# A change to a kernel

A Trainium2 kernel in raw Bass. Each change is traced through the code before it is run; then its result is given, and at the end why.

## The inputs

From the reference program:

~~~python
kernel_name = 'mk_hybrid_d1_jaxref_r4_891d67'
~~~

The reference program's inputs, by name, type and shape:

~~~text
L0_attn_a_x: float32 [8, 512, 256]
L0_attn_a_w_qkv: float32 [256, 3072]
L0_attn_a_w_out: float32 [1024, 256]
L0_attn_a_b_out: float32 [256]
L0_attn_b_w_aq: float32 [256, 8, 128]
L0_attn_b_w_ak: float32 [256, 8, 128]
L0_attn_b_w_av: float32 [256, 8, 128]
L0_attn_b_w_ao: float32 [8, 128, 256]
L0_ffn_norm_w: float32 [256]
L0_ffn_gate_w: float32 [8, 256]
L0_ffn_gate_b: float32 [8]
L0_ffn_mlp1_w: float32 [8, 512, 256]
L0_ffn_mlp1_b: float32 [8, 512]
L0_ffn_mlp2_w: float32 [8, 256, 256]
L0_ffn_mlp2_b: float32 [8, 256]
~~~

## The kernel

This version passes the check below. Parts that the changes do not touch are left out, as marked.

~~~python
from contextlib import ExitStack
import numpy as np
import concourse.bass as bass
from concourse import mybir
F32 = mybir.dt.float32
F32R = mybir.dt.float32r
I32 = mybir.dt.int32
U32 = mybir.dt.uint32
ALU = mybir.AluOpType
ACT = mybir.ActivationFunctionType
AX = mybir.AxisListType.X
NB, N, D = 8, 512, 256
TT = N // 128
NT = NB * TT
NU = NB * 8
E, HID = 8, 256
NS = 2 * NT + E - 1
NSP = 72
# ... lines 19 to 25 left out
K1, L1 = 6, 40
L2 = NS - L1
SLOPES = [2.0 ** (-0.5 * (i + 1)) for i in range(16)]
C_ID, C_TRI, C_P, C_TOK, C_I8, C_EB, C_B8, C_UP, C_IOTA = 0, 128, 256, 257, 321, 329, 330, 338, 354
C_PAD = C_IOTA + L1
# ... lines 31 to 39 left out
def program(nc, T):
# ... lines 41 to 45 left out
    with ctx:
        def sb(name, shape, dt=F32, c=ctx):
            return c.enter_context(nc.sbuf_tensor(name, shape, dt))
        bank = [ctx.enter_context(nc.psum_tensor(f"bank{i}", [128, 512], F32)) for i in range(8)]
        hD = [dram(f"hD{i}", [NT * 128, D]) for i in range(2)]
        rD = [dram(f"rD{i}", [NT * 128, D]) for i in range(2)]
        yD = [dram(f"yD{i}", [PLACES + 512, D]) for i in range(2)]
# ... lines 53 to 63 left out
        bout = sb("bout", [128, D])
# ... lines 65 to 70 left out
        WO = sb("WO", [128, 8, D])
# ... lines 72 to 77 left out
        etab = sb("etab", [1, NSP], I32)
# ... lines 79 to 90 left out
        ef = sb("ef", [128, L1])
        on = sb("on", [128, NSP], F32R)
        ra = sb("ra", [128, L1])
        Sel = sb("Sel", [128, 2, L1])
        ls = sb("ls", [128, 2, L1])
        pl = sb("pl", [128, 2, L1])
# ... lines 97 to 114 left out
        d_sc, d_z, r_cn, r_tab, r_et, r_sel = (sem(n) for n in ("d_sc", "d_z", "r_cn", "r_tab", "r_et", "r_sel"))
        d_id, r_val, r_st, r_ls = (sem(n) for n in ("d_id", "r_val", "r_st", "r_ls"))
        d_g, f_x = [sem(f"d_g{i}") for i in range(4)], sem("f_x")
# ... lines 118 to 120 left out
        class Phase:
            def __init__(self, s, nx):
# ... lines 123 to 125 left out
                self.a_xT, self.a_q, self.a_exp, self.a_pt = (sem(n + s) for n in ("a_xT", "a_q", "a_exp", "a_pt"))
# ... lines 127 to 139 left out
        def gate_buffers(b):
            return (b("st", [128, 2, TT, 6]), b("mv", [128, 2, TT, 2]), b("ve", [128, 2, TT]),
                    b("rstd", [128, 2, TT]), b("hh", [128, TT, D]), b("ss", [128, TT]),
                    b("r2", [128, TT]), b("lg", [128, TT, E]), b("v8", [128, TT, E]), b("i8", [128, TT, E], U32),
                    b("if8", [128, TT, E]), b("dv", [128, TT]))
        def top_two(e, q, piece, bt, lg, v8, i8, if8, dv):
            g0 = bt * TT
# ... lines 147 to 170 left out
            else:
                e.wait_ge(q.a_ev, bt + 1)
                e.tensor_scalar(w1[:, g0:g0 + TT], dv[:], 1.0, None, ALU.add).then_inc(q.v_w, 1)
                e.wait_ge(q.v_w, 3 * bt + 1)
                e.reciprocal(w1[:, g0:g0 + TT], w1[:, g0:g0 + TT]).then_inc(q.v_w, 1)
                e.wait_ge(q.v_w, 3 * bt + 2)
                e.tensor_tensor(w2[:, g0:g0 + TT], w1[:, g0:g0 + TT], dv[:], ALU.mult).then_inc(q.v_w, 1)
# ... lines 178 to 217 left out
        def put_ids(e, ph, bt, n):
# ... lines 219 to 227 left out
            e.indirect_dma_start(slotD[ph], bass.IndirectOffsetOnAxis(ap=dI[:, t, j:j + 1], axis=0), cst[:, col:col + 1],
                                 None).then_inc(d_sc, 16)
        Gs = []
        def gather(e, ph, q, a):
# ... lines 232 to 235 left out
            if a == L1:
                e.wait_ge(r_ls, 4 * ph + 4)
                e.wait_ge(q.d_h, 16 * NB)
            if a > 3:
                e.wait_ge(f_x, NS * ph + a - 3)
            rows = hD[ph][0:K1 * N] if a < L1 else hD[ph]
            e.indirect_dma_start(Gs[ph][:, a % 4], None, rows, bass.IndirectOffsetOnAxis(
# ... lines 243 to 255 left out
        def listing(e, ph, k, piece):
            b, n, off = steps(ph, k), (L1, L2)[k], (0, L1)[k]
# ... lines 258 to 298 left out
            elif piece in (7, 8):
                e.wait_ge(r_tab, b + 7 + k)
                if piece == 7 + k:
                    e.tensor_scalar(on[:, off:off + n], ef[:, 0:n], float(E - 1), cst[:, C_EB:C_EB + 1], ALU.min, ALU.is_equal)
                    e.tensor_scalar(etab[:, off:off + n], ef[0:1, 0:n], float(E - 1), None, ALU.min).then_inc(r_et, 1)
# ... lines 304 to 321 left out
            elif piece == 12:
                e.tensor_scalar(Sz[:, 1:E + 1], S8[:, 0:E], float(L1), None, ALU.min)
# ... lines 324 to 336 left out
        def pick(e, ph, k):
            n = (L1, L2)[k]
# ... lines 339 to 343 left out
        def places(e, ph, k, piece):
            n, off, b = (L1, L2)[k], (0, L1)[k], 4 * (2 * ph + k)
# ... lines 346 to 362 left out
        def attention_a():
# ... lines 364 to 370 left out
            with c:
# ... lines 372 to 384 left out
                q.spare = nc.sbuf_base + 2 * TT * D * 4
                X = b("X", [128, 3, TT, D])
                xn = b("xn", [128, TT, D])
# ... lines 388 to 394 left out
                def x_bank(bt, kc):
                    return bank[6] if bt or kc else bank[7]
# ... lines 397 to 410 left out
                def tensor(e):
                    def turn4(src, kc, out, o=bank[7]):
                        for t in range(TT):
                            i = e.transpose(o[:, t * 128:(t + 1) * 128], src[:, t, kc * 128:(kc + 1) * 128], ident)
                        i.then_inc(out, 1)
                    def xpose(bt, kc):
# ... lines 417 to 419 left out
                        turn4(xn, kc, q.m_x, x_bank(bt, kc))
# ... lines 421 to 491 left out
                    def turn_p(h, part):
# ... lines 493 to 496 left out
                        if n > 1:
                            e.wait_ge(q.a_pt, n - 1)
# ... lines 499 to 505 left out
                    def attend(u):
                        g = u // 4
                        e.wait_ge(q.a_pt, 6 * u + 6)
# ... lines 509 to 575 left out
                    for u in range(NU):
                        bt, p = divmod(u, 8)
                        nx = bt + 1 < NB
                        for hl in range(2):
                            h = 2 * u + hl
                            if h + 2 < 2 * NU:
# ... lines 582 to 591 left out
                            if u + 2 + hl < NU:
# ... lines 593 to 622 left out
                def scalar(e):
                    def split(n):
# ... lines 625 to 630 left out
                        e.copy(Wh[:, kc, cs], OT[:, n % 8]).then_inc(a_whi, 1)
                    def x_high(bt, kc):
# ... lines 633 to 636 left out
                        e.copy(xTh[:, bt % 2, kc], x_bank(bt, kc)[:]).then_inc(q.a_xT, 1)
                    def high(u, j):
# ... lines 639 to 643 left out
                        for hl in range(2):
                            own = slice(64 * hl, 64 * hl + 64)
                            e.copy((QS, KS)[j][own, u % 2, hl], bank[j][own, :]).then_inc(q.a_q, 1)
# ... lines 647 to 656 left out
                    def copy_p(h, part):
# ... lines 658 to 663 left out
                        e.copy(PT[:, h % 2, PTO[cs[0]]:PTO[cs[0]] + w], bank[4 + n % 2][:, 0:w]).then_inc(q.a_pt, 1)
                    def heads(u):
# ... lines 666 to 670 left out
                        e.copy(OT[:, u % 8], bank[6][:]).then_inc(q.a_o, 1)
                    def gate_high(bt, kc):
# ... lines 673 to 677 left out
                        e.copy(hT[:, kc], bank[7][:]).then_inc(q.a_hT, 1)
# ... lines 679 to 696 left out
                    e.copy(bh[:], stage[:, 0, 0:48]).then_inc(a_bh, 1)
# ... lines 698 to 700 left out
                    for u in range(NU):
                        bt, p = divmod(u, 8)
                        nx = bt + 1 < NB
                        for hl in range(2):
# ... lines 705 to 712 left out
                            if h + 2 < 2 * NU:
                                exps(h + 2)
                            if u + 2 + hl < NU:
# ... lines 716 to 722 left out
                def vector(e):
# ... lines 724 to 751 left out
                    def gate_in(bt, half):
# ... lines 753 to 759 left out
                        for t in (2 * half, 2 * half + 1):
                            i = e.tensor_scalar(hh[:, t, 1:D], X[:, bt % 3, t, 1:D], mvs[:, 1, t, 0:1], r2[:, t:t + 1],
# ... lines 762 to 764 left out
                    def x_low(bt, kc):
                        e.wait_ge(q.a_xT, turned(bt, kc))
                        e.tensor_tensor(xTl[:, bt % 2, kc], x_bank(bt, kc)[:], xTh[:, bt % 2, kc].bitcast(F32),
# ... lines 768 to 911 left out
                    for u in range(NU):
                        bt, p = divmod(u, 8)
                        nx = bt + 1 < NB
                        for hl in range(2):
                            h = 2 * u + hl
                            n = h + 2
                            if n < 2 * NU:
# ... lines 919 to 927 left out
                            if u + 2 < NU:
# ... lines 929 to 947 left out
                def gpsimd(e):
# ... lines 949 to 1003 left out
                    for u in range(NU):
                        bt, p = divmod(u, 8)
                        scale(2 * u + 1)
                        if u == NU - 1:
# ... lines 1008 to 1034 left out
                def sync(e):
# ... lines 1036 to 1098 left out
                    e.wait_ge(q.m_qk, 2 * NU)
# ... lines 1100 to 1102 left out
        def attention_b(experts_finals, q_a, places_0):
# ... lines 1104 to 1111 left out
            with c:
                Qh, Ql, Kh, Kl = (b(f"q{i}", [128, 2, 512], F32R) for i in range(4))
                tab = b("tab", [128, 3, 512])
                xn = b("xn", [128, TT, D])
# ... lines 1116 to 1120 left out
                yg = b("yg", [128, 4, 2, D])
                V = b("V", [128, 2, TT, 512])
                PT = b("PT", [128, 2, WIDE])
                xl = b("xl", [128, TT, D])
# ... lines 1125 to 1127 left out
                q.spare = nc.sbuf_base + 2 * TT * D * 4
                X = b("X", [128, 3, TT, D])
# ... lines 1130 to 1177 left out
                def tensor(e):
                    def turn4(src, kc, out, o=bank[7]):
                        for t in range(TT):
                            i = e.transpose(o[:, t * 128:(t + 1) * 128], src[:, t, kc * 128:(kc + 1) * 128], ident)
# ... lines 1182 to 1274 left out
                    def turn_p(u, part):
# ... lines 1276 to 1279 left out
                        if n > 1:
                            e.wait_ge(q.a_pt, n - 1)
# ... lines 1282 to 1290 left out
                    def attend(u):
                        g = u // 4
                        e.wait_ge(q.a_pt, 3 * u + 3)
# ... lines 1294 to 1348 left out
                    for u in range(NU):
                        bt, p = divmod(u, 8)
                        nx = bt + 1 < NB
                        if u + 1 < NU:
# ... lines 1353 to 1377 left out
                        if u + 3 < NU:
# ... lines 1379 to 1397 left out
                def scalar(e):
                    def x_high(bt, kc):
# ... lines 1400 to 1403 left out
                        e.copy(xTh[:, kc], bank[7 - 7 * kc][:]).then_inc(q.a_xT, 1)
                    def high(u):
                        for j, H in enumerate((Qh, Kh)):
# ... lines 1407 to 1409 left out
                            e.copy(H[:, u % 2], rf[:, j]).then_inc(q.a_q, 1)
                    def v_copy(g, t):
# ... lines 1412 to 1414 left out
                        e.copy(V[:, g % 2, t], v_bank(g, t)[:]).then_inc(a_v, 1)
# ... lines 1416 to 1433 left out
                    def copy_p(u, part):
# ... lines 1435 to 1440 left out
                        e.copy(PT[:, u % 2, PTO[cs[0]]:PTO[cs[0]] + w], bank[4 + n % 2][:, 0:w]).then_inc(q.a_pt, 1)
                    def heads(u):
# ... lines 1443 to 1445 left out
                        e.copy(OT[:, u % 8], bank[6][:]).then_inc(q.a_o, 1)
                    def gate_in(bt):
# ... lines 1448 to 1452 left out
                        else:
                            e.copy(hh[:, :, 0:1], ones[:, 0:TT].rearrange("p (t a) -> p t a", a=1))
                        for t in range(TT):
                            i = e.activation(hh[:, t, 1:D], xl[:, t, 1:D], ACT.Copy, scale=r2[:, t:t + 1])
                        i.then_inc(q.h_in, 1)
                    def gate_high(bt, kc):
# ... lines 1459 to 1461 left out
                        e.copy(hT[:, kc], bank[7][:]).then_inc(q.a_hT, 1)
# ... lines 1463 to 1484 left out
                    for u in range(NU):
# ... lines 1486 to 1494 left out
                        if u + 2 < NU:
# ... lines 1496 to 1498 left out
                        v = u + 3 < NU and (u + 3) % 4 == 0
                        if v:
                            v_copy((u + 3) // 4, 0)
                        if u + 1 < NU:
# ... lines 1503 to 1505 left out
                        if u + 1 < NU:
# ... lines 1507 to 1510 left out
                        if u + 1 < NU:
# ... lines 1512 to 1524 left out
                def vector(e):
# ... lines 1526 to 1652 left out
                    for u in range(NU):
                        bt, p = divmod(u, 8)
                        nx = bt + 1 < NB
                        if u + 1 < NU:
# ... lines 1657 to 1665 left out
                        if u + 1 < NU and (v or u + 3 >= NU):
                            invert(u + 1)
                        if u + 3 < NU:
# ... lines 1669 to 1677 left out
                def gpsimd(e):
# ... lines 1679 to 1727 left out
                    for u in range(NU):
                        bt, p = divmod(u, 8)
                        if u + 2 < NU:
# ... lines 1731 to 1738 left out
                        if u + 3 < NU:
# ... lines 1740 to 1743 left out
                        if u == NU - 1:
# ... lines 1745 to 1774 left out
                def sync(e):
# ... lines 1776 to 1785 left out
                    e.wait_ge(q_a.p_xs, NB)
                    e.wait_ge(q_a.d_r, 16 * NB)
                    for bt in range(3):
                        fetch_x(e, bt)
                    for k in range(4):
                        e.wait_ge(experts_finals[-4 + k][0], 16 * ((LA + 3 - k) // 4))
                    e.wait_ge(q_a.d_h, 16 * NB)
                    fetch(e, 0)
                    e.wait_ge(experts_finals[0][0], NS)
                    e.dma_start(tab[:], T["tab"][1]).then_inc(d_tab, 16)
                    experts_over(e)
                    for s, n in experts_finals[-4:]:
                        e.wait_ge(s, n)
                    fetch(e, 1)
                    fetch(e, 2)
                    for bt in range(1, NB):
                        if bt == NB - 1:
                            fetch_ids(e, 1, 0)
                        if bt + 2 < NB:
                            fetch(e, bt + 2)
                        if bt < NB - 1:
                            store(bt - 1)
                        else:
                            store_h(bt - 1)
                        if bt + 2 < NB:
                            fetch_x(e, bt + 2)
                    return store, store_r
            return (tensor, scalar, vector, gpsimd, sync), q, (first_turn, first_sum, first_normal, first_deviation)
        d_br = sem("d_br")
        d_y = [sem(f"d_y{i}") for i in range(4)]
        a_fx, v_fx, f_up, v_gl, a_sg, v_ac = (
            sem(n) for n in ("a_fx", "v_fx", "f_up", "v_gl", "a_sg", "v_ac"))
        f_a, a_at, f_dn, a_y = (sem(n) for n in ("f_a", "a_at", "f_dn", "a_y"))
        d_end, a_fin, v_fin, d_xr = (sem(n) for n in ("d_end", "a_fin", "v_fin", "d_xr"))
        def experts(ph, q):
            c = ExitStack()
            last = ph == 1
            T0 = ph * NS
            BL = NB - 1
            def b(name, shape, dt=F32):
                return sb(f"{name}f_{ph}", shape, dt, c)
            with c:
                def weights():
                    return b("W1l", [128, E, 2, 512], F32R), b("W2", [128, E, 2, D])
                if not last:
                    W1l, W2 = weights()
                    W1h = W1A
                    reach(PB + 80 * 1024, "gap_6", c)
                XTh = b("XTh", [128, 2, 2, 128], F32R)
                XTl = b("XTl", [128, 2, 2, 128], F32R)
                gl, li, sg, ac = (b(n, [128, 3, HID]) for n in ("gl", "li", "sg", "ac"))
                AT = b("AT", [128, 2, 2, 128])
                Y = b("Y", [128, 4, D])
                BR = b("BR", [128, D], F32R)
                if last:
                    reach(PB + 36 * 1024, "gap_2", c)
                    W1h = b("W1h", [128, E, 2, 512], F32R)
                    reach(PB + 72 * 1024, "gap_3", c)
                    xr = b("xr", [128, NB, TT, D])
                    reach(R2, "gap_4", c)
                    W1l, W2 = weights()
                    free = b("room", [128, 2048])
                    places_0 = None
                else:
                    assert nc.sbuf_base <= R2
                    Wh, Wl = WhB, WlB
                    reach(R2 + 60 * 1024, "gap_8", c)
                    y012, xn0 = b("y012", [128, 3, 2, D]), b("xn0", [128, D])
                reach(q.spare, f"gap_7{ph}", c)
                G = b("G", [128, 4, D])
                Gs.append(G)
                if not last:
                    y3, xn123 = b("y3", [128, 2, D]), b("xn123", [128, 3, D])
                    assert nc.sbuf_base <= R2 + 76 * 1024
                    places_0 = ([y012[:, t] for t in range(3)] + [y3[:]], [xn0[:]] + [xn123[:, t] for t in range(3)])
                if last:
                    free2 = b("rooms", [128, 2, 2048])
                    wide = W1h[:].bitcast(F32).rearrange("p x k n -> p (x k n)")
                    three = [free[:], free2[:, 0], free2[:, 1]]
                    rooms = three + three + [wide[:, 0:2048], wide[:, 2048:4096]]
# ... lines 1866 to 1900 stand in the diff
                            e.matmul(o[:], XTh[:, k, kc], wh, start=kc == 0, stop=False)
                            e.matmul(o[:], XTh[:, k, kc], wl, start=False, stop=False)
# ... lines 1903 to 1912 stand in the diff
                    def down(a):
                        k, o = a % 2, bank[4 + a % 2][:, 0:D]
                        if a == 0:
                            e.wait_ge(d_w2, (16, 112)[ph])
                            e.wait_ge(q.a_pt, (6, 3)[ph] * NU)
                            e.wait_ge(d_br, 32 * ph + 32)
# ... lines 1919 to 1933 stand in the diff
                    outproj(BL, 0)
                    up(2)
# ... lines 1936 to 1941 stand in the diff
                            up(a + 3)
                        if a + 1 < NS:
                            flip_a(a + 1)
                        if a == NS - 1 and not last:
                            e.wait_ge(v_gl, 3 * (NS - 2) + 2)
                            begin[0](e)
                        down(a)
                        if a == 0:
                            outproj(BL, 1)
                        elif a == 7:
                            gate_turn(BL, 0)
                        elif a == 8:
                            gate_turn(BL, 1)
                        elif a == 9:
                            gate_logits(BL)
                        elif a == 14:
                            e.wait_ge(q.v_lg, NB)
                            rank(e, ph, BL)
                        elif a == 17:
                            e.wait_ge(r_op, 2 * (NB * ph + NB) - 1)
                            tally(e, ph, 1)
                        elif a == 31:
                            pick(e, ph, 1)
                def scalar(e, late):
# ... lines 1966 to 1972 stand in the diff
                        e.copy(XTh[:, k], src).then_inc(a_fx, 1)
                    def gate(a):
                        e.wait_ge(v_gl, 3 * (T0 + a) + 1)
                        if a > 2:
                            e.wait_ge(v_ac, T0 + a - 2)
# ... lines 1978 to 1984 stand in the diff
                        e.copy(AT[:, k], src).then_inc(a_at, 1)
                    def y_copy(a):
                        e.wait_ge(f_dn, T0 + a + 1)
                        if a > 3:
                            e.wait_ge(d_y[a % 4], 16 * (ph * ((NS + 3 - a % 4) // 4) + a // 4))
                        e.copy(Y[:, a % 4], bank[4 + a % 2][:, 0:D]).then_inc(a_y, 1)
                    def split(n):
                        cn, kc = SPLIT[n]
                        cs = slice(cn * 512, (cn + 1) * 512)
                        if n == 0:
                            e.wait_ge(q.m_o, NU)
                            e.wait_ge(q.m_y, 2 * NB)
                        e.wait_ge(d_st[n % 2], 16 * (n // 2) + 48)
                        e.copy(Wh[:, kc, cs], stage[:, n % 2]).then_inc(a_whi, 1)
                    def weigh(bt, t):
                        g = bt * TT + t
                        if t == 0:
                            e.wait_ge(d_st[bt], STAGED[bt] + 32)
                        y1 = rooms[bt][:, 1, t]
                        e.activation(y1, y1, ACT.Copy, scale=w2[:, g:g + 1]).then_inc(a_fin, 1)
                    scores_over(e)
                    x_high(0)
                    x_high(1)
                    gate(0)
                    gate(1)
                    x_high(2)
                    gate(2)
# ... lines 2012 to 2024 stand in the diff
                            gate_in(BL)
                        elif a == 7:
                            gate_high(BL, 0)
                        elif a == 8:
                            gate_high(BL, 1)
                        elif a == 12:
                            ratio(BL)
                        if last and a in DONE_AT:
                            n = DONE_AT.index(a)
# ... lines 2034 to 2039 stand in the diff
                                weigh(bt, t)
                def vector(e, late, begin=None):
# ... lines 2042 to 2048 stand in the diff
                        k, o = a % 3, up_bank(a)
                        g0 = 3 * (T0 + a)
                        e.wait_ge(f_up, T0 + a + 1)
                        e.tensor_scalar(gl[:, k], o[:, 0:HID], LIMIT, None, ALU.min).then_inc(v_gl, 1)
# ... lines 2053 to 2058 stand in the diff
                            e.wait_ge(f_a, T0 + a - 2)
                        e.tensor_tensor(ac[:, k], li[:, k], sg[:, k], ALU.mult).then_inc(v_ac, 1)
                    def split(n):
                        cn, kc = SPLIT[n]
                        cs = slice(cn * 512, (cn + 1) * 512)
                        e.wait_ge(a_whi, 12 + n + 1)
                        e.tensor_tensor(Wl[:, kc, cs], stage[:, n % 2], Wh[:, kc, cs].bitcast(F32),
                                        ALU.subtract).then_inc(v_wlo, 1)
                    def behind(a):
                        if a == 0:
                            residual(BL, 1)
                        elif a == 1:
                            for t in range(TT):
                                stats(1, BL, t)
                            gather_stats(1, BL)
                        elif a == 3:
                            for t in range(TT):
                                normal(1, BL, t)
                        elif a == 4 and not last:
                            gate_in(BL, 0)
                            gate_in(BL, 1)
                        elif a in (9, 10, 11, 12):
                            top_two(e, q, a - 9, BL, *top)
                        elif a == 13:
                            route(e, q, ph, BL, 0)
                        elif a == 14:
                            top_two(e, q, 4, BL, *top)
                            route(e, q, ph, BL, 1)
                        elif a == 15:
                            route(e, q, ph, BL, 2)
                        elif a == 16:
                            route(e, q, ph, BL, 3)
                            route(e, q, ph, BL, 4)
                        elif 18 <= a < 18 + LIST_PIECES[1] // 2:
                            listing(e, ph, 1, 2 * (a - 18))
                            listing(e, ph, 1, 2 * (a - 18) + 1)
                        elif a in (32, 33):
                            for piece in range(3):
                                places(e, ph, 1, 3 * (a - 32) + piece)
                    def finish(bt, t):
                        g = bt * TT + t
                        if t == 0:
                            e.wait_ge(d_xr, 16 * NB)
                            e.wait_ge(d_st[bt], STAGED[bt] + 32)
                        e.scalar_tensor_tensor(xr[:, bt, t], rooms[bt][:, 0, t], w1[:, g:g + 1], xr[:, bt, t], ALU.mult,
                                               ALU.add).then_inc(v_fin, 1)
                    def finish_second(bt):
                        e.wait_ge(v_fin, 5 * bt + 4)
                        e.wait_ge(a_fin, TT * bt + TT)
                        e.tensor_tensor(xr[:, bt], xr[:, bt], rooms[bt][:, 1], ALU.add).then_inc(v_fin, 1)
                    scores_over(e)
                    e.memset(BR[:].bitcast(F32), 0.0).then_inc(v_set, 1)
# ... lines 2111 to 2129 stand in the diff
                            begin[2](e, 2 * (a - 68))
                            begin[2](e, 2 * (a - 68) + 1)
                        if last and a in DONE_AT:
                            n = DONE_AT.index(a)
                            if n % 3 < 2:
                                finish(n // 3, 2 * (n % 3))
                                finish(n // 3, 2 * (n % 3) + 1)
                            else:
                                finish_second(n // 3)
                    if last:
                        for bt in range(len(DONE_AT) // 3, NB):
                            for t in range(TT):
                                finish(bt, t)
                            finish_second(bt)
                def gpsimd(e, late, begin=None):
                    deviation, mean_square, residual = late
                    def scatter(a):
                        e.wait_ge(a_y, T0 + a + 1)
                        e.indirect_dma_start(yD[ph], bass.IndirectOffsetOnAxis(ap=place[:, a:a + 1], axis=0), Y[:, a % 4],
                                             None).then_inc(d_y[a % 4], 16)
                    scores_over(e)
                    for n in range(4):
                        put_ids(e, ph, BL - 1, n)
                    gather(e, ph, q, 4)
                    gather(e, ph, q, 5)
                    gather(e, ph, q, 6)
                    for n in range(4, 8):
                        put_ids(e, ph, BL - 1, n)
                    for a in range(NS):
                        if a + 7 < NS:
                            gather(e, ph, q, a + 7)
                        if 16 <= a < 28 and a % 3 != 0:
                            put_ids(e, ph, BL, (a - 16) - (a - 16 + 1) // 3)
                        if a == 2:
                            deviation(1, BL)
# ... lines 2165 to 2173 stand in the diff
                def sync(e, late):
                    store, store_r = late
                    def flat(w):
                        return w.bitcast(F32).rearrange("p x k n -> p x (k n)")
                    if not last:
                        e.dma_start(flat(W1l[:]), w1lD).then_inc(d_w, 16)
                        e.dma_start(flat(W1h[:, W1_STAY:E]), w1hD[:, W1_STAY:E]).then_inc(d_w, 16)
                        e.dma_start(W2[:], T["w2"]).then_inc(d_w2, 16)
                    else:
                        e.wait_ge(q.m_v, 8 * NB)
                        e.dma_start(flat(W1l[:, 2:6:3]), w1lD[:, 2:6:3]).then_inc(d_w, 16)
                        for x in (0, 6):
                            e.dma_start(W2[:, x:x + 2], T["w2"][:, x:x + 2]).then_inc(d_w2, 16)
                        e.wait_ge(q.p_cb, 8 * (NB - 2))
                        e.dma_start(flat(W1h[:, 5:7]), w1hD[:, 5:7]).then_inc(d_w, 16)
                        for half, units in ((0, NU - 4), (1, NU)):
                            cs = slice(512 * half, 512 * half + 512)
                            e.wait_ge(q.m_qk, 2 * units)
                            for x in (0, 3, 6):
                                e.dma_start(W1l[:, x:x + 2, half].bitcast(F32), w1lD[:, x:x + 2, cs]).then_inc(d_w, 16)
                            for x in (2 + half, 4 + half):
                                e.dma_start(W2[:, x], T["w2"][:, x]).then_inc(d_w2, 16)
                        e.dma_start(flat(W1h[:, 0:2]), w1hD[:, 0:2]).then_inc(d_w, 16)
                        e.wait_ge(q.m_o, NU - 4)
                        e.dma_start(flat(W1h[:, 7:8]), w1hD[:, 7:8]).then_inc(d_w, 16)
                        store_r(BL - 1)
                        e.wait_ge(q.a_q, 2 * NU)
                        e.wait_ge(q.p_lo, 2 * NU)
                        e.dma_start(flat(W1h[:, 2:5]), w1hD[:, 2:5]).then_inc(d_w, 16)
                    scores_over(e)
                    e.wait_ge(v_set, ph + 5)
                    for i in range(2):
                        rows = BR[8 * i:8 * i + 8].bitcast(F32)
                        e.dma_start(rows, bD[i:i + 1, E * 512:].rearrange("a (x n) -> (a x) n", x=E)).then_inc(d_br, 16)
                    store(BL)
                    if last:
                        e.wait_ge(q.p_xs, NB)
                        e.wait_ge(q.d_r, 16 * NB)
                        for bt in range(NB):
                            if bt == NB // 2:
                                fetch_ids(e, ph, 1)
                            e.wait_ge(f_up, T0 + (14 + 3 * bt if bt < NB // 2 else 24 + 4 * bt))
                            e.dma_start(xr[:, bt], rDv[1][bt]).then_inc(d_xr, 16)
                    else:
                        e.wait_ge(q.m_lg, NB)
                        for n in range(12):
                            cn, kc = SPLIT[n]
                            if n == 4:
                                fetch_ids(e, ph, 1)
                            if n > 1:
                                e.wait_ge(v_wlo, 12 + n - 1)
                            e.dma_start(stage[:, n % 2], T["qkv"][1][:, kc, cn * 512:(cn + 1) * 512]).then_inc(d_st[n % 2], 16)
                        e.dma_start(WO[:], T["wo"][1]).then_inc(d_wo, 16)
                    if last:
                        outv = T["out"].rearrange("b (t p) d -> b p t d", p=128)
                        def fetch_rows(bt):
                            for j in (1, 0):
                                e.dma_start(rooms[bt][:, j], chosen(1, j, bt)).then_inc(d_st[bt], 16)
                        def store_out(bt):
                            e.wait_ge(v_fin, 5 * bt + 5)
                            e.dma_start(outv[bt], xr[:, bt]).then_inc(d_end, 16)
                        for k in range(4):
                            e.wait_ge(d_y[k], 16 * ph * ((NS + 3 - k) // 4) + 16 * ((LA + 3 - k) // 4))
                        e.wait_ge(q.h_in, NB)
                        for bt in range(3):
                            fetch_rows(bt)
                        for bt in range(3):
                            store_out(bt)
                            fetch_rows(bt + 3)
                        all_chosen(e)
                        e.wait_ge(f_up, T0 + NS)
                        e.wait_ge(f_dn, T0 + NS)
                        for bt in range(K1, NB):
                            fetch_rows(bt)
                        for bt in range(3, NB):
                            store_out(bt)
                        e.wait_ge(d_end, 16 * NB)
                finals = [(f_up, T0 + NS), (f_dn, T0 + NS), (a_y, T0 + NS), (v_ac, T0 + NS), (v_wlo, 24), (d_wo, 32)]
                finals += [(q.d_r, 16 * NB), (q.v_w, 3 * NB)]
                finals += [(d_y[k], 16 * (ph + 1) * ((NS + 3 - k) // 4)) for k in range(4)]
# ... lines 2254 to 2289 left out
def constants():
# ... lines 2291 to 2304 left out
    cst[:, C_IOTA:C_IOTA + L1] = np.arange(L1)[None, :]
# ... lines 2306 to 2320 left out
def kernel(**inputs):
# ... lines 2322 to 2332 left out
    arrays["qkv1"] = rows(_np.concatenate([g[f"attn_b_w_a{n}"].reshape(D, 1024) for n in "qkv"], axis=1))
    arrays["wo0"] = rows(g["attn_a_w_out"])
    arrays["wo1"] = rows(g["attn_b_w_ao"].reshape(1024, D))
# ... lines 2336 to 2339 left out
    m1 = g["ffn_mlp1_w"].reshape(E, HID, 2, D).transpose(0, 2, 1, 3).reshape(E, 2 * HID, 2, 128)
    arrays["w1"] = _np.ascontiguousarray(m1.transpose(3, 0, 2, 1).reshape(128, E, 4 * HID))
    m2 = g["ffn_mlp2_w"].reshape(E, D, 2, 128)
# ... lines 2343 to 2351 left out
    t["out"] = nc.dram_tensor("out_0", (NB, N, D), F32, kind="ExternalOutput").ap()
# ... lines 2353 to 2358 left out
~~~

## The check

Each version is built for the chip and then run in the instruction-level simulator with its race detector on. The run must end, and the outputs must be finite and agree with the reference within bounds. A version can fail by a data race, a semaphore race, a deadlock, NaN or inf, wrong values, a read of memory that it has not written, or a refusal by the build. The simulator fills memory that was never written with NaN and refuses most reads of bytes that still belong to an earlier tile.

## Change 1, to the kernel above

~~~diff
--- before.py
+++ after.py
@@ -1866,35 +1866,39 @@
                     rooms = [m.rearrange("p (j t d) -> p j t d", j=2, t=TT) for m in rooms]
                 def up_bank(a):
                     return bank[(0, 1, 6)[a % 3]]
+                def half_of(o, a):
+                    return o[:, 256 * (a % 2):256 * (a % 2) + 256]
                 def scores_over(e):
                     e.wait_ge(q.m_s, (6, 3)[ph] * NU)
                     e.wait_ge(q.v_mx, (8, 4)[ph] * NU)
                     e.wait_ge(q.m_x, 2 * NB)
                 def tensor(e, late, begin=None):
                     outproj, gate_turn, gate_logits = late
+                    def expert(a):
+                        if a == 0:
+                            e.wait_ge(r_et, 2 * ph + 1)
+                        if a == L1:
+                            e.wait_ge(r_et, 2 * ph + 2)
+                        return e.value_load(etab[0:1, a:a + 1], min_val=0, max_val=E - 1)
                     def flip_x(a):
-                        o = bank[2]
+                        o = half_of(bank[2], a)
                         e.wait_ge(d_g[a % 4], 16 * (ph * ((NS + 3 - a % 4) // 4) + a // 4 + 1))
                         if a == 0:
                             e.wait_ge(q.v_mx, (8, 4)[ph] * NU)
-                        else:
-                            e.wait_ge(v_fx, T0 + a)
+                        elif a > 1:
+                            e.wait_ge(v_fx, T0 + a - 1)
                         for kc in range(2):
                             i = e.transpose(o[:, kc * 128:(kc + 1) * 128], G[:, a % 4, kc * 128:(kc + 1) * 128], ident)
                         i.then_inc(f_x, 1)
                     def up(a):
                         k, o = a % 2, up_bank(a)
                         if a == 0:
-                            e.wait_ge(r_et, 2 * ph + 1)
                             e.wait_ge(p_w1, 2 * E)
                             e.wait_ge(d_w, (32, 208)[ph])
-                        if a == L1:
-                            e.wait_ge(r_et, 2 * ph + 2)
                         e.wait_ge(v_fx, T0 + a + 1)
                         if a > 2:
                             e.wait_ge(v_gl, 3 * (T0 + a - 3) + 2)
-                        r = e.value_load(etab[0:1, a:a + 1], min_val=0, max_val=E - 1)
-                        ex = bass.ds(r, 1)
+                        ex = bass.ds(chosen_expert[a], 1)
                         for kc in range(2):
                             wh = W1h[:, ex, kc].rearrange("p x n -> p (x n)")
                             wl = W1l[:, ex, kc].rearrange("p x n -> p (x n)")
@@ -1903,10 +1907,10 @@
                             i = e.matmul(o[:], XTl[:, k, kc], wh, start=False, stop=kc == 1)
                         i.then_inc(f_up, 1)
                     def flip_a(a):
-                        o = bank[3]
+                        o = half_of(bank[3], a)
                         e.wait_ge(v_ac, T0 + a + 1)
-                        if a:
-                            e.wait_ge(a_at, T0 + a)
+                        if a > 1:
+                            e.wait_ge(a_at, T0 + a - 1)
                         for kc in range(2):
                             i = e.transpose(o[:, kc * 128:(kc + 1) * 128], ac[:, a % 3, kc * 128:(kc + 1) * 128], ident)
                         i.then_inc(f_a, 1)
@@ -1919,15 +1923,17 @@
                         e.wait_ge(a_at, T0 + a + 1)
                         if a > 1:
                             e.wait_ge(a_y, T0 + a - 1)
-                        r = e.value_load(etab[0:1, a:a + 1], min_val=0, max_val=E - 1)
-                        ex = bass.ds(r, 1)
+                        ex = bass.ds(chosen_expert[a], 1)
                         e.matmul(o, on[:, a:a + 1].broadcast_to([128, 128]), BR[:], start=True, stop=False)
                         for kc in range(2):
                             i = e.matmul(o, AT[:, k, kc], W2[:, ex, kc].rearrange("p x n -> p (x n)"), start=False,
                                          stop=kc == 1)
                         i.then_inc(f_dn, 1)
+                    chosen_expert = {}
                     flip_x(0)
                     flip_x(1)
+                    for a in range(3):
+                        chosen_expert[a] = expert(a)
                     up(0)
                     up(1)
                     flip_x(2)
@@ -1936,6 +1942,8 @@
                     flip_x(3)
                     flip_a(0)
                     for a in range(NS):
+                        if a + 3 < NS:
+                            chosen_expert[a + 3] = expert(a + 3)
                         if a + 4 < NS:
                             flip_x(a + 4)
                         if a + 3 < NS:
@@ -1966,7 +1974,7 @@
                     gate_in, gate_high, ratio = late
                     def x_high(a):
                         k = a % 2
-                        src = bank[2][:, 0:256].rearrange("p (a b) -> p a b", a=2)
+                        src = half_of(bank[2], a).rearrange("p (a b) -> p a b", a=2)
                         e.wait_ge(f_x, T0 + a + 1)
                         if a > 1:
                             e.wait_ge(f_up, T0 + a - 1)
@@ -1978,7 +1986,7 @@
                         e.activation(sg[:, a % 3], gl[:, a % 3], ACT.Sigmoid, scale=ALPHA).then_inc(a_sg, 1)
                     def turned(a):
                         k = a % 2
-                        src = bank[3][:, 0:256].rearrange("p (a b) -> p a b", a=2)
+                        src = half_of(bank[3], a).rearrange("p (a b) -> p a b", a=2)
                         e.wait_ge(f_a, T0 + a + 1)
                         if a > 1:
                             e.wait_ge(f_dn, T0 + a - 1)
@@ -2012,13 +2020,14 @@
                     x_high(3)
                     turned(0)
                     for a in range(NS):
+                        if a:
+                            y_copy(a - 1)
                         if a + 4 < NS:
                             x_high(a + 4)
                         if a + 1 < NS:
                             turned(a + 1)
                         if a + 3 < NS:
                             gate(a + 3)
-                        y_copy(a)
                         if a % 4 == 2 and a > 17 and a // 4 <= 15 and not last:
                             split(a // 4 - 4)
                         if a == 4 and last:
@@ -2034,6 +2043,7 @@
                             if n % 3 < 2:
                                 weigh(n // 3, 2 * (n % 3))
                                 weigh(n // 3, 2 * (n % 3) + 1)
+                    y_copy(NS - 1)
                     if last:
                         for bt in range(len(DONE_AT) // 3, NB):
                             for t in range(TT):
@@ -2042,7 +2052,7 @@
                     residual, stats, gather_stats, normal, gate_in, top = late
                     def x_low(a):
                         k = a % 2
-                        src = bank[2][:, 0:256].rearrange("p (a b) -> p a b", a=2)
+                        src = half_of(bank[2], a).rearrange("p (a b) -> p a b", a=2)
                         e.wait_ge(a_fx, T0 + a + 1)
                         e.tensor_tensor(XTl[:, k], src, XTh[:, k].bitcast(F32), ALU.subtract).then_inc(v_fx, 1)
                     def act(a):
@@ -2053,6 +2063,8 @@
                         e.tensor_scalar(li[:, k], o[:, HID:2 * HID], LIMIT, -LIMIT, ALU.min, ALU.max).then_inc(v_gl, 1)
                         e.wait_ge(v_gl, g0 + 2)
                         e.scalar_tensor_tensor(li[:, k], li[:, k], 1.0, gl[:, k], ALU.add, ALU.mult).then_inc(v_gl, 1)
+                    def act_end(a):
+                        k, g0 = a % 3, 3 * (T0 + a)
                         e.wait_ge(v_gl, g0 + 3)
                         e.wait_ge(a_sg, T0 + a + 1)
                         if a > 2:
@@ -2111,19 +2123,24 @@
                     x_low(0)
                     x_low(1)
                     act(0)
+                    act_end(0)
                     act(1)
+                    act_end(1)
                     x_low(2)
                     residual(BL, 0)
                     act(2)
+                    act_end(2)
                     x_low(3)
                     for a in range(NS):
                         if a + 4 < NS:
                             x_low(a + 4)
+                        if a + 3 < NS:
+                            act(a + 3)
                         if a % 4 == 3 and a > 17 and a // 4 <= 15 and not last:
                             split(a // 4 - 4)
+                        behind(a)
                         if a + 3 < NS:
-                            act(a + 3)
-                        behind(a)
+                            act_end(a + 3)
                         if not last and 62 <= a < 66:
                             begin[1](e, a - 62)
                         elif not last and a in (68, 69):
@@ -2165,9 +2182,11 @@
                             mean_square(BL)
                         elif a == 7:
                             residual(BL)
-                        scatter(a)
+                        if a:
+                            scatter(a - 1)
                         if not last and 63 <= a < 67:
                             begin[3](e, a - 63)
+                    scatter(NS - 1)
                 def all_chosen(e):
                     for k in range(4):
                         e.wait_ge(d_y[k], 16 * (ph + 1) * ((NS + 3 - k) // 4))
~~~

### Trace

1. Hunks in order.
 - `half_of(o, a)`: columns 0:256 or 256:512 of a bank, by a%2.
 - `expert(a)`: takes over the r_et waits and the `value_load` from `up` and `down`.
 - `flip_x`: writes `half_of(bank[2], a)`; its v_fx wait moves from T0+a to T0+a-1, for a > 1 only.
 - `up`, `down`: use `chosen_expert[a]`.
 - `flip_a`: writes `half_of(bank[3], a)`; its a_at wait moves from T0+a to T0+a-1, for a > 1 only.
 - Tensor loop: expert(0..2) after flip_x(1), then expert(a+3) each trip.
 - `x_high`, `turned`, `x_low`: read the halves.
 - Scalar loop: `y_copy(a-1)` at the start of trip a, the last one after the loop.
 - Vector: `act` is split into `act` and `act_end`, with `split` and `behind(a)` between them.
 - GpSimd: `scatter(a-1)` in trip a, the last one after the loop.

2. Expert registers. expert(0) waits r_et at 2*ph+1, then reads etab[0:1, 0:1]. L1 = 40, so expert(40) is called in trip 37 and waits r_et at 2*ph+2. The second list's pieces 7 and 8 run in `behind` at a = 21 and 22, and piece 7+k is the one that increments, so a = 22 for k = 1. Tensor reaches trip 37 later and vector does not need it for that increment. In trip a the values a through a+3 are held, all loaded before use: up(a+3) uses the load of its own trip, down(0) uses the load made before the loop. The last load is expert(70) in trip 67, NS = 71. The same etab bytes are read, still after their r_et wait. This part closes.

3. Do the moved vector pieces form a cycle? Trip a issues x_low(a+4), act(a+3), behind(a), act_end(a+3). behind(0) can wait on outproj(BL, 1), which tensor issues after down(0). Before that stand flip_x(4), needing v_fx T0+3; up(3), needing v_fx T0+4 and v_gl 3*T0+2; flip_a(1), needing v_ac T0+2. x_low(3), act(0) and act_end(1) precede the loop, so act_end(3) is not needed. At a = 9, gate_logits comes after flip_a(10), which needs act_end(10) from vector trip 7. At a = 17, tally comes after flip_a(18), which needs act_end(18) from trip 15. At a = 31, pick comes after flip_a(32), which needs act_end(32) from trip 29. Each need is met before the `behind` that could depend on it.

4. Scalar order. ratio(BL) in trip 12 stands after gate(15), which waits v_gl at 3*(T0+15)+1. act(15) supplies that in vector trip 12 before behind(12). turned(13) needs flip_a(13), hence act_end(13) from vector trip 10. No cycle appears. The reuse of gl holds: act_end(a) precedes act(a+3), and act_end(a) waits a_sg at T0+a+1, so gate(a) has read gl. The reuse of li holds because act(a+3) waits f_up at T0+a+4 from up(a+3), which tensor issues after flip_a(a), and flip_a(a) waits v_ac at T0+a+1, which is act_end(a). sg is overwritten by gate(a) only after v_ac reaches T0+a-2, which is act_end(a-3).

5. Late output copies. y_copy(a-1) is issued in scalar trip a. down(a) waits a_y at T0+a-1, which is y_copy(a-2), issued in scalar trip a-1. For a = 2, y_copy(0) is in scalar trip 1. That needs f_dn T0+1 from down(0), with no circle. scatter(a-1) follows y_copy(a-1); y_copy(a) waits the d_y count of scatter(a-4), issued in trip a-3, whose gather(a+4) needs only flip_x(a). Closing calls are y_copy(70) and scatter(70), so all 71 increments of a_y and 71 scatters remain. The Y buffers and d_y totals close.

6. Half columns and bytes. flip_x(0) writes bank[2] columns 0:256, flip_x(1) columns 256:512, flip_x(2) columns 0:256. flip_x(2) waits v_fx at T0+1, the increment of x_low(0), which itself waited a_fx at T0+1 for x_high(0). In a middle trip flip_x(30) waits T0+29, so x_low(28) is done; flip_x(70) waits T0+69, so x_low(68) is done. The bytes of one half are never overwritten early. XTh and XTl keep their waits: x_high(a) waits f_up at T0+a-1. These transposes do not accumulate, so a flag cleared in the other half costs no value. At byte level this closes.

7. Is byte order enough for a PSUM bank? A bank is 2 KiB per partition, 512 fp32, so both halves of bank[2] are one bank, and all operands span the same four quadrants. The Trainium skill's page on PSUM states that a TensorE write and a ScalarE or VectorE read of one bank and quadrant at once collide even at disjoint columns, and that ordering must be by bank and quadrant rather than by address. Trace the first trip:
 - flip_x(0) increments f_x to T0+1.
 - x_high(0) waits f_x at T0+1 and then reads bank[2] 0:256.
 - flip_x(1) waits only d_g[1], since `elif a > 1` excludes it, and writes bank[2] 256:512.
Nothing printed makes flip_x(1) wait for x_high(0), nor x_high(0) wait for f_x at T0+2. The removed wait, v_fx at T0+1, held exactly this pair apart.

8. Does a later wait order the pair? For a = 2, flip_x(2) waits for x_low(0), while x_high(1) and x_low(1) may still be reading columns 256:512 of the same bank. For a = 30, it waits for x_low(28); x_high(29) and x_low(29) stay unordered with the write. up(27), issued before flip_x(31) on the tensor queue, needs v_fx T0+28 only. The exposure lasts the whole phase.

9. bank[3] likewise. flip_a(1) waits v_ac T0+2 and no a_at. turned(0) waits f_a T0+1 and reads 0:256 while flip_a(1) writes 256:512. v_ac T0+2 comes from act_end(1), which waits a_sg T0+2. Scalar issues gate(1) before turned(0), so this says nothing of turned(0). flip_a(a) for a > 1 waits turned(a-2) only. This is also unordered.

10. Weighing. The register moves, the act split and the delayed copies close without a cycle, and values would be right where no collision occurs. What remains is the unordered TensorE write against ScalarE and VectorE reads in banks 2 and 3, first at flip_x(1) against x_high(0). It follows from missing edges on every schedule, although actual overlap depends on timing, and a check that compares bytes only would leave it unseen. The forecast is a PSUM bank conflict, reported as a data race.

Verdict before the run: it fails with a data race (chance of passing: 24 in 100).

### Result

The version failed with a data race.

~~~text
PsumBankConflict: PSUM bank conflict (core 0): Activation READ(bank2) and the earlier PE WRITE(bank2) both use PSUM bank 2, partitions 0-31, and nothing orders them: the earlier instruction is PE instruction #4434 and engine Activation is only synchronized with PE instructions through #4432.
Prior Instruction I-6086 :  PE Matmult out=[dt.float32@bank2_set+384:[[512, 128], [1, 128]]] in=[dt.float32@cst_set:[[466, 128], [1, 128]], dt.float32@Gf_0_set+384:[[1024, 128], [1, 128]]] start_tensor_calc=True stop_tensor_calc=True is_transpose=True tile_size=(128, 128) tile_position=(0, 0)  update:S[f_x]++1
Current Instruction I-21330 : ACT TensorCopy wait:S[f_x]>=1 out=[dt.float32r@XThf_0_set:[[512, 128], [1, 256]]] in=[dt.float32@bank2_set:[[512, 128], [1, 256]]]  update:S[a_fx]++1
~~~

## Trying a fix

Step 7 found this fault. The PE write at bank2+384 from Gf_0+384 is the second transpose of `flip_x(1)`; the Activation read, waiting for f_x at 1, is `x_high(0)`. Steps 8 and 9 name the later trips and bank 3. Both shortened waits must order whole banks again.

~~~diff
--- before.py
+++ after.py
@@ -1886,6 +1886,6 @@
                         if a == 0:
                             e.wait_ge(q.v_mx, (8, 4)[ph] * NU)
-                        elif a > 1:
-                            e.wait_ge(v_fx, T0 + a - 1)
+                        else:
+                            e.wait_ge(v_fx, T0 + a)
                         for kc in range(2):
                             i = e.transpose(o[:, kc * 128:(kc + 1) * 128], G[:, a % 4, kc * 128:(kc + 1) * 128], ident)
@@ -1910,6 +1910,6 @@
                         o = half_of(bank[3], a)
                         e.wait_ge(v_ac, T0 + a + 1)
-                        if a > 1:
-                            e.wait_ge(a_at, T0 + a - 1)
+                        if a:
+                            e.wait_ge(a_at, T0 + a)
                         for kc in range(2):
                             i = e.transpose(o[:, kc * 128:(kc + 1) * 128], ac[:, a % 3, kc * 128:(kc + 1) * 128], ident)
~~~

Each flip now follows every read of its bank by the step before. `x_low(a + 3)` stands in vector trip a-1 and `turned(a)` in scalar trip a-1, so neither wait closes a circle. The early expert loads, the halves, the split `act` and the delayed copies stay. Risks are left-out users of columns 256:512 and the delayed scatters against the unprinted `LA` and `DONE_AT`; a pass is the likelier outcome. Chance of passing: 80 in 100.

The patched version passed the check.

The pass confirms that the two restored whole-bank waits let the kernel run through without a conflict or deadlock; it was not run on a chip. The patch cures both banks and adds no order that the original kernel lacked. It gives up the overlap between a flip and the previous step's reads, so the column halves now gain nothing. For a = 0, `x_low(3)` and `turned(0)` stand before the loop, not in trip a-1. The bank 3 hunk was not tested alone.

## Why change 1 failed

The deciding rule, from the Trainium skill's PSUM page and the message, is that engines must be ordered by bank and quadrant, even at disjoint columns. Before the change, `e.wait_ge(v_fx, T0 + a)` held each later flip until the previous `x_low`, and hence `x_high`, had read bank 2; `e.wait_ge(a_at, T0 + a)` did the same for `turned` and bank 3.

On a chip, the page says a TensorE write overlapping a ScalarE read raises `PSUM_COLLISION` and returns wrong data; whether they overlap in time here was not run.

The trace in hindsight. The forecast before the first run was right. Step 7 decided it and named the reported pair.

Step 8 is false in "For a = 2 ... x_high(1) and x_low(1) may still be reading": `up(1)` precedes `flip_x(2)` on the tensor queue and waits `v_fx` at T0 + 2, so `x_low(1)` is done. "The exposure lasts the whole phase" is false too: `up(2)` waits T0 + 3 before `flip_x(3)`, so the exposure covers `flip_x(1)` and resumes at `flip_x(4)`. "needs v_fx T0+28 only" omits the wait on `v_gl` for `up(27)`, and the last `up` before `flip_x(31)` is `up(29)`, which waits `v_fx` at T0 + 30; `x_low(30)` stays unordered with `flip_x(31)` all the same. Step 5's "needs only flip_x(a)" is false for gather(40), in GpSimd trip 33, which also waits for `r_ls` and `q.d_h`.

The failing run settles that for two engines in one PSUM bank and quadrant the checker goes by bank, not byte. Step 9's bank 3 fault is sound from the code, though no message shows it; the patched version orders that bank again. Its pass also bears out that the early expert loads, the split `act` and the delayed copies and scatters close without a deadlock.

To carry over. When one PSUM bank is split into column halves to loosen a wait between two engines that access it, check that every cross-engine pair on that bank and quadrant is still ordered, counting waits of earlier instructions on the same queue.
